# A change to a kernel

A Trainium2 kernel in Tile. Each change is traced through the code before it is run; then its result is given, and at the end why.

## The kernel

This version passes the check below. Lines that stand in the diff are not repeated here, as marked.

~~~python
from collections import deque
from contextlib import ExitStack
import concourse.bass as bass
import concourse.tile as tile
from concourse import mybir
from concourse.masks import make_identity, make_upper_triangular
from concourse._compat import with_exitstack
F32 = mybir.dt.float32
BF16 = mybir.dt.bfloat16
I32 = mybir.dt.int32
AF = mybir.ActivationFunctionType
ALU = mybir.AluOpType
AX = mybir.AxisListType
PSUM = bass.MemoryType.PSUM
P = 128
TS = 16
SC = 4
NS = 2
NH = 4
@with_exitstack
def kernel_body(
    ctx: ExitStack,
    tc: tile.TileContext,
    x: bass.AP,
    h0: bass.AP,
    w_ih: bass.AP,
    w_hh: bass.AP,
    b_ih: bass.AP,
    b_hh: bass.AP,
    w_gate: bass.AP,
    w_gate_up: bass.AP,
    w_down: bass.AP,
    w_sh_gate_up: bass.AP,
    w_sh_down: bass.AP,
    out: bass.AP,
):
    nc = tc.nc
    B, T, D = x.shape
    G3 = w_ih.shape[1]
    E = w_gate.shape[1]
    IM = w_down.shape[1]
    ISH = w_sh_down.shape[0]
    NQ = D // P
    NB = T // TS
    NSH = ISH // IM
    NF = IM // P
    assert B * TS == P and D == 512 and G3 == 3 * D and IM == 256 and ISH % IM == 0
    NTOK = B * T
    NT = (2 * NTOK - E) // P + E
    NM = NTOK // P
    NW = NQ + NF
    assert NT <= P and E * NW == 2 * 2 * 3 * NQ
    const = ctx.enter_context(tc.tile_pool(name="const", bufs=1))
    wts = ctx.enter_context(tc.tile_pool(name="wts", bufs=1))
# ... lines 55 to 115 stand in the diff
    seeds_n = const.tile([P, SC, P], F32, name="seeds_n")
    seed_hn = const.tile([P, P], F32, name="seed_hn")
    states = [const.tile([P, NQ, 32], F32, name=f"hT_{i}") for i in range(NH)]
    for st in [*seeds, seeds_n, seed_hn, *states]:
        nc.vector.memset(st, 0.0)
    tri = const.tile([P, P], BF16, name="tri")
    make_upper_triangular(nc, tri, val=1.0, diag=False)
    ones = const.tile([P, P], BF16, name="ones")
    nc.gpsimd.memset(ones, 1.0)
    before = const.tile([P, E, E], F32, name="before")
    upto = const.tile([P, E, E], F32, name="upto")
    nc.gpsimd.memset(before, 0.0)
    nc.gpsimd.memset(upto, 0.0)
    for e in range(E):
        if e:
            nc.gpsimd.memset(before[:, e, 0:e], 1.0)
        nc.gpsimd.memset(upto[:, e, 0 : e + 1], 1.0)
    def counting(name, n, base, step, channel):
        i = const.tile([P, n], I32, name=f"{name}_i")
        nc.gpsimd.iota(i, [[step, n]], base=base, channel_multiplier=channel)
        f = const.tile([P, n], F32, name=name)
        nc.vector.tensor_copy(f, i)
        return f
    part = counting("part", 1, 0, 0, 1)
    first_place = counting("first_place", E, 0, NTOK, 0)
    full = counting("full", NM, 0, P, 0)
    behind = counting("behind", 1, P - 1, 0, -1)
    ahead = counting("ahead", 1, 1 - P, 0, 1)
    row_of = counting("row_of", 1, 0, 0, 1)
    seq_i = const.tile([P, 1], I32, name="seq_i")
    nc.gpsimd.iota(seq_i, [[0, 1]], base=0, channel_multiplier=1)
    nc.vector.tensor_scalar(seq_i, seq_i, TS.bit_length() - 1, None, ALU.arith_shift_right)
    nc.vector.tensor_scalar(seq_i, seq_i, T - TS, None, ALU.mult)
# ... lines 149 to 154 stand in the diff
            dram.tile([4, B, TS, P], F32, name=f"gid_n_{i}"),
            dram.tile([4, B, TS, 2 * P], F32, name=f"gid_rz_{i}"),
# ... lines 157 to 177 stand in the diff
    lanes = we[:, 1, 1, 0:P].bitcast(I32)
# ... lines 179 to 217 stand in the diff
        def part(cols, last):
            issue(cols)
            if last and end is not None:
                end()
        return (
            MM,
            lambda: part(slice(0, D), True),
            [(MM / 2, lambda i=i: part(HALVES[i], i == 1)) for i in range(2)],
        )
    def project(k, g):
        box = {}
        def issue(q, cols):
            if q == 0 and cols.start == 0:
# ... lines 231 to 265 stand in the diff
        nT_of[c] = two.tile([P, SC, NQ, 32], F32, tag="nT", name=f"nT_{c}", bufs=1)
        nc.vector.transpose(
            nT_of[c].rearrange("p t q b -> p (t q b)"), seeds_n.rearrange("p t a -> p (t a)")
        )
    nT_of = {}
    def open_gate(n, g):
        if n >= T:
            return
# ... lines 274 to 293 stand in the diff
                    )
        def turned(g):
            gT = state.tile([P, NQ, 32], F32, tag=f"{g}T", name=f"{g}T_{n}")
            nc.vector.transpose(gT.rearrange("p a b -> p (a b)"), banks[g][:, 0:P])
            return gT[:, :, 0:B]
        def made(name):
            return state.tile([P, NQ, B], F32, tag=name, name=f"{name}_{n}")
        gr = turned("r")
        r = made("r")
        nc.scalar.activation(r, gr, AF.Sigmoid)
        open_gate(n + 1, "r")
        gn = turned("n")
        nt = made("nt")
        nc.vector.tensor_tensor(nt, gn, r, ALU.mult)
        open_gate(n + 1, "n")
        nc.vector.tensor_tensor(nt, nT_of[c][:, ts, :, 0:B], nt, ALU.add)
        nn = made("nn")
        nc.scalar.activation(nn, nt, AF.Tanh)
        gz = turned("z")
        z = made("z")
        nc.scalar.activation(z, gz, AF.Sigmoid)
        open_gate(n + 1, "z")
        hn = made("hn")
# ... lines 317 to 336 stand in the diff
        of_j = lg.unsqueeze(1).broadcast_to([P, E, E])
        of_e = lg.unsqueeze(2).broadcast_to([P, E, E])
        gt = two.tile([P, E, E], F32, tag="gt", name=f"gt_{k}", bufs=1)
        eq = two.tile([P, E, E], F32, tag="eq", name=f"eq_{k}", bufs=1)
        nc.vector.tensor_tensor(gt, of_j, of_e, ALU.is_gt)
        nc.vector.tensor_tensor(eq, of_j, of_e, ALU.is_equal)
        nc.vector.tensor_tensor(eq, eq, before, ALU.mult)
        nc.vector.tensor_tensor(gt, gt, eq, ALU.add)
        rank = two.tile([P, E], F32, tag="rank", name=f"rank_{k}")
        nc.vector.tensor_reduce(rank, gt, AX.X, ALU.add)
        rank_of[k] = rank
    def weigh(k):
        lg, rank = lg_of.pop(k), rank_of.pop(k)
        ch = two.tile([P, 2, E], F32, tag="ch", name=f"ch_{k}")
        for i in range(2):
            nc.vector.tensor_scalar(ch[:, i, :], rank, float(i), None, ALU.is_equal)
        any_ = two.tile([P, E], BF16, tag="any", name=f"any_{k}")
        nc.vector.tensor_tensor(any_, ch[:, 0, :], ch[:, 1, :], ALU.add)
        any_of[k] = any_
        gap8 = two.tile([P, E], F32, tag="gap8", name=f"gap8_{k}")
        nc.vector.tensor_tensor(gap8, ch[:, 0, :], ch[:, 1, :], ALU.subtract)
        nc.vector.tensor_tensor(gap8, gap8, lg, ALU.mult)
        gap = two.tile([P, 1], F32, tag="gap", name=f"gap_{k}")
        nc.vector.tensor_reduce(gap, gap8, AX.X, ALU.add)
        w2 = two.tile([P, 2], F32, tag="w2", name=f"w2_{k}")
        nc.scalar.activation(w2[:, 0:1], gap, AF.Sigmoid)
        nc.scalar.activation(w2[:, 1:2], gap, AF.Sigmoid, scale=-1.0)
        chosen[k] = ch
        weight_of[k] = w2
    def weigh_all(k):
        ch, w2 = chosen.pop(k), weight_of.pop(k)
        comb = said_0[:, :, 1]
        nc.vector.tensor_scalar(comb, ch[:, 0, :], w2[:, 0:1], None, ALU.mult)
        nc.vector.scalar_tensor_tensor(comb, ch[:, 1, :], w2[:, 1:2], comb, ALU.mult, ALU.add)
        nc.vector.tensor_scalar(
            said_0[:, :, 0], row_of.broadcast_to([P, E]), 0.0, None, ALU.add
        )
# ... lines 374 to 382 stand in the diff
            last = two.tile([P, E], F32, tag="last", name="last", bufs=1)
            nc.vector.tensor_scalar(last, any_, ahead, behind, ALU.mult, ALU.add)
            pl = two.tile([P, E], I32, tag="pl_0", name="pl_0", bufs=1)
            nc.vector.tensor_tensor(pl, place, last, ALU.add)
            nc.vector.tensor_copy(count, any_)
        else:
            ch, w2 = chosen.pop(k), weight_of.pop(k)
            nc.vector.tensor_tensor(ch, ch, place.unsqueeze(1).broadcast_to([P, 2, E]), ALU.mult)
            plf = two.tile([P, 2], F32, tag="plf", name=f"plf_{k}")
            nc.vector.tensor_reduce(plf, ch, AX.X, ALU.add)
            pl = two.tile([P, 2], I32, tag="pl", name=f"pl_{k}")
            nc.vector.tensor_copy(pl, plf)
            nc.vector.tensor_scalar(
                said[k % 2][:, :, 0], row_of.broadcast_to([P, 2]), float(k * TS), None, ALU.add
            )
            nc.vector.tensor_copy(said[k % 2][:, :, 1], w2)
            nc.vector.tensor_tensor(count, count, any_, ALU.add)
        places_of[k] = pl
    def enter(k, i):
        pl = places_of[k]
        nc.gpsimd.indirect_dma_start(
            out=listed.rearrange("r p v -> (r p) v"),
            out_offset=bass.IndirectOffsetOnAxis(ap=pl[:, i : i + 1], axis=0),
            in_=(said[k % 2] if k else said_0)[:, i, :],
# ... lines 407 to 419 stand in the diff
    def lay_tiles(part_no):
        if part_no == 0:
            ps = ps_mm.tile([P, E], F32, tag="mm", name="cntp")
# ... lines 423 to 429 stand in the diff
                full.unsqueeze(1).broadcast_to([P, E, NM]),
                ALU.is_gt,
            )
            nt = small([E], "nte")
            nc.vector.tensor_reduce(nt, more, AX.X, ALU.add)
            ee = small([E, E], "ee")
            nc.vector.tensor_tensor(ee, upto, nt.unsqueeze(1).broadcast_to([P, E, E]), ALU.mult)
            cum = small([E], "cum")
            nc.vector.tensor_reduce(cum, ee, AX.X, ALU.add)
            past = small([E], "past")
            nc.vector.tensor_scalar(past, cum, part, None, ALU.is_le)
            ex = small([1], "ex")
            nc.vector.tensor_reduce(ex, past, AX.X, ALU.add)
            spread = small([NT], "spread", BF16)
            nc.vector.tensor_scalar(spread, ident[:, 0:NT], ex, None, ALU.mult)
            nc.vector.tensor_tensor(past, past, nt, ALU.mult)
            no = small([1], "no")
            nc.vector.tensor_reduce(no, past, AX.X, ALU.add)
            nc.vector.tensor_tensor(no, part, no, ALU.subtract)
# ... lines 449 to 455 stand in the diff
                in_=listed.rearrange("r p v -> r (p v)"),
                in_offset=bass.IndirectOffsetOnAxis(ap=at, axis=0),
            )
            laid.update(spread=spread, got=got)
        elif part_no == 1:
            ps = ps_mm.tile([P, NT], F32, tag="mm", name="exp")
            nc.tensor.matmul(ps, ones, laid["spread"], start=True, stop=True)
            steer = small([NT], "steer", I32)
            nc.vector.tensor_scalar(steer, ps, float(E - 1), None, ALU.min)
            laid["steer"] = steer
        else:
            ps = for_transposes([2, P], "listp")
            for v in range(2):
                nc.tensor.transpose(ps[:, v, :], laid["got"][:, :, v], ident)
            row = small([NT], "row", I32)
            nc.vector.tensor_copy(row, ps[:, 0, 0:NT])
            share = small([NT], "share")
            nc.vector.tensor_copy(share, ps[:, 1, 0:NT])
            laid.update(row=row, share=share)
    po_of = {}
    def gated(ps, act):
        nc.scalar.activation(act, ps[:, 0:IM], AF.Sigmoid)
# ... lines 478 to 489 stand in the diff
        def turn():
# ... lines 491 to 565 stand in the diff
        if i < NT:
            xr_of[i] = xpool.tile([P, D], F32, tag="x", name=f"xr_{i}")
            nc.gpsimd.indirect_dma_start(
                out=xr_of[i],
                out_offset=None,
                in_=rows.rearrange("b t d -> (b t) d"),
                in_offset=bass.IndirectOffsetOnAxis(ap=laid["row"][:, i : i + 1], axis=0),
            )
    def tile_unit(i):
        box = {}
        def before_():
            ps = for_transposes([NQ, P], f"xrTp_{i}")
            xr = xr_of.pop(i)
            for q in range(NQ):
                nc.tensor.transpose(ps[:, q, :], xr[:, q * P : (q + 1) * P], ident)
            xrT = two.tile([P, NQ, P], F32, tag="xrT", name=f"xrT_{i}")
            nc.scalar.copy(xrT, ps)
            box["xrT"] = xrT
            fetch_rows(i + 2)
        def weights(w):
            if "e" not in box:
                box["e"] = nc.values_load(
                    laid["steer"][0:1, i : i + 1],
                    engines=(mybir.EngineType.PE,),
                    min_val=0,
# ... lines 591 to 597 stand in the diff
            if f == NF - 1:
                y = two.tile([P, D], F32, tag="y", name=f"y_{i}")
                nc.vector.tensor_scalar(
                    y, box["y"], laid["share"][:, i : i + 1], None, ALU.mult
                )
                nc.gpsimd.indirect_dma_start(
                    out=out.rearrange("b t d -> (b t) d"),
                    out_offset=bass.IndirectOffsetOnAxis(
                        ap=laid["row"][:, i : i + 1], axis=0
                    ),
                    in_=y,
                    in_offset=None,
                    compute_op=ALU.add,
                )
        return unit(
            f"t{i}",
            box,
            lambda q: box["xrT"][:, q, :],
# ... lines 616 to 696 stand in the diff
            step(n)
            if (n + 1) % SC == 0 and n + 1 < T:
                turn_seeds((n + 1) // SC)
                if (n + 1) // SC + NS - 1 < T // SC:
                    load_seeds((n + 1) // SC + NS - 1)
            for _, work in at.get(t, ()):
                work()
            if loads and (k < 2 or k == NB - 1 or t % 2):
                loads.popleft()()
# ... lines 706 to 748 stand in the diff
    "L0_ffn_w_gate", "L0_ffn_w_gate_up", "L0_ffn_w_down", "L0_ffn_w_sh_gate_up", "L0_ffn_w_sh_down",
]
_OUTS = [((8, 256, 512), "float32")]
def kernel(**inputs):
    import numpy as _np
    import concourse.bacc as _bacc
    import concourse.tile as _tile
    from concourse import mybir as _mybir
    from concourse.bass_utils import run_bass_kernel_spmd as _run
    nc = _bacc.Bacc("TRN2", target_bir_lowering=False, num_devices=1)
    arrays, args = {}, []
    for name in _INS:
        a = _np.ascontiguousarray(inputs[name])
        arrays[f"in_{name}_dram"] = a
        args.append(nc.dram_tensor(f"in_{name}_dram", a.shape, _mybir.dt.from_np(a.dtype), kind="ExternalInput").ap())
    for i, (shape, dtype) in enumerate(_OUTS):
        dt = _mybir.dt.from_np(_np.dtype(dtype))
        args.append(nc.dram_tensor(f"out_{i}_dram", shape, dt, kind="ExternalOutput").ap())
    with _tile.TileContext(nc) as tc:
        kernel_body(tc, *args)
    r = _run(nc, [arrays], core_ids=[0])
    return r.results[0]["out_0_dram"]
~~~

## The check

Each version is built for the chip and then run in the instruction-level simulator with its race detector on. The run must end, and the outputs must be finite and agree with the reference within bounds. A version can fail by a data race, a semaphore race, a deadlock, NaN or inf, wrong values, a read of memory that it has not written, or a refusal by the build. The simulator fills memory that was never written with NaN and refuses most reads of bytes that still belong to an earlier tile. Tile gives a tile its slot at its first write; tiles of one tag take their slots in the order in which the code first writes them, while other ready work may be reordered; a deadlock over slots is found when the kernel is built. The race detector takes semaphore waits and drains, with what follows from them, as order. Queue order serves between TensorE's matmuls and transposes, except in the row-tile case below; on another engine it does not order a compute instruction's write after an earlier compute instruction's read, whatever the distance. It also counts as data races, when nothing orders them, two engines on one PSUM bank and 32-partition quadrant, reads included; two matmuls from different row tiles of one tiling mode into one bank and quadrant; and two Pool instructions in which different Q7 cores both read or both write the same 16 partitions, the cores being counted from each operand's start partition. A wait on an engine's compute instruction covers its earlier compute instructions. Most reads of SBUF or PSUM bytes last written under another tensor's name are refused, padding included.

## Change 1, to the kernel above

~~~diff
--- before.py
+++ after.py
@@ -55,61 +55,74 @@
     xpool = ctx.enter_context(tc.tile_pool(name="xpool", bufs=3))
     state = ctx.enter_context(tc.tile_pool(name="state", bufs=1))
     two = ctx.enter_context(tc.tile_pool(name="two", bufs=2))
-    three = ctx.enter_context(tc.tile_pool(name="three", bufs=2))
+    three = ctx.enter_context(tc.tile_pool(name="three", bufs=3))
     dram = ctx.enter_context(tc.tile_pool(name="dram", bufs=1, space=bass.MemoryType.DRAM))
     ps_gru = ctx.enter_context(tc.tile_pool(name="ps_gru", bufs=1, space=PSUM))
     ps_mm = ctx.enter_context(tc.tile_pool(name="ps_mm", bufs=3, space=PSUM))
-    ps_t = ctx.enter_context(tc.tile_pool(name="ps_t", bufs=1, space=PSUM))
-    ps_o = ctx.enter_context(tc.tile_pool(name="ps_o", bufs=1, space=PSUM))
+    ps_o = ctx.enter_context(tc.tile_pool(name="ps_o", bufs=2, space=PSUM))
     ctx.enter_context(tc.manual_schedule())
     x_tiles = {}
-    def load_x(k, queue=nc.sync):
-        xt = xpool.tile([P, D], F32, tag="x", name=f"x_{k}")
-        queue.dma_start(xt, x[:, k * TS : (k + 1) * TS, :])
+    NG = 4
+    def by_turns(t_, k):
+        v = t_.rearrange("(g c) t (j m) -> j c t g m", c=2, j=4)[:, :, k * TS : (k + 1) * TS]
+        return [(slice(32 * j + TS * c, 32 * j + TS * (c + 1)), v[j, c]) for j in range(4) for c in range(2)]
+    def load_x(k, queues=(nc.sync,)):
+        xt = xpool.tile([P, NG, P], F32, tag="x", name=f"x_{k}")
+        for i, (ps, src) in enumerate(by_turns(x, k)):
+            queues[i % len(queues)].dma_start(xt[ps], src)
         x_tiles[k] = xt
-    load_x(0)
+    def by_state(w):
+        v = w.rearrange("(j q i) n -> j i q n", j=4, i=32)
+        return [(slice(32 * j, 32 * j + 32), v[j]) for j in range(4)]
+    load_x(0, (nc.sync, nc.scalar))
     we = wts.tile([P, E, NW, D], F32, name="we")
     wih = we[:, E - 2 : E].rearrange("p e w n -> p (e w n)").rearrange("p (q n) -> p q n", q=NQ)
     whh = we[:, E - 4 : E - 2].rearrange("p e w n -> p (e w n)").rearrange("p (q n) -> p q n", q=NQ)
-    for g in range(3):
-        nc.sync.dma_start(
-            wih[:, :, g * D : (g + 1) * D],
-            w_ih[:, g * D : (g + 1) * D].rearrange("(q p) n -> p q n", p=P),
-        )
     bias = const.tile([P, G3], F32, name="bias")
     bias_row = we[0:1, 0, 0:3].rearrange("p w n -> p (w n)")
+    bias_h = we[0:1, 0, 3:5].rearrange("p w n -> p (w n)")
     nc.scalar.dma_start(bias_row, b_ih.unsqueeze(0))
-    bias_h = we[0:1, 0, 3:5].rearrange("p w n -> p (w n)")
     nc.scalar.dma_start(bias_h, b_hh[0 : 2 * D].unsqueeze(0))
+    for g in range(3):
+        cols = slice(g * D, (g + 1) * D)
+        for ps, src in by_state(w_ih[:, cols]):
+            nc.sync.dma_start(wih[ps, :, cols], src)
     h = state.tile([P, NQ, 32], F32, name="h")
     nc.vector.memset(h, 0.0)
-    h0v = h0.rearrange("b (q j i) -> b j q i", q=NQ, j=4)
+    h0v = h0.rearrange("b (j q i) -> b j q i", q=NQ, j=4)
     for j in range(4):
         nc.scalar.dma_start(h[32 * j : 32 * j + B], h0v[:, j])
     load_x(1)
-    for q in range(NQ):
-        nc.sync.dma_start(whh[:, q, :], w_hh[q * P : (q + 1) * P, :])
-    wg = wts.tile([P, NQ, E], F32, name="wg")
+    for g in (0, 2, 1):
+        cols = slice(g * D, (g + 1) * D)
+        for ps, src in by_state(w_hh[:, cols]):
+            nc.sync.dma_start(whh[ps, :, cols], src)
+    wg = wts.tile([P, NQ, 32], F32, name="wg")
+    nc.vector.memset(wg, 0.0)
     wsu = [wts.tile([P, NQ, 2, IM], F32, name=f"wsu_{c}") for c in range(NSH)]
     wsd = [wts.tile([P, NF, D], F32, name=f"wsd_{c}") for c in range(NSH)]
     loads = deque()
-    def load(tile_, src):
-        loads.append(lambda: nc.gpsimd.dma_start(tile_, src))
+    def load(*parts):
+        def issue():
+            for tile_, src in parts:
+                nc.gpsimd.dma_start(tile_, src)
+        loads.append(issue)
     def load_shared():
-        load(wg, w_gate.rearrange("(q p) e -> p q e", p=P))
-        up = w_sh_gate_up.rearrange("(q p) (two c f) -> p q two c f", p=P, two=2, f=IM)
+        load(*((wg[ps, :, 0:E], src) for ps, src in by_state(w_gate)))
+        up = w_sh_gate_up.rearrange("d (two c f) -> two c d f", two=2, f=IM)
         down = w_sh_down.rearrange("(c f p) n -> c p f n", p=P, f=NF)
         for c in range(NSH):
             for two_i in range(2):
-                for q in range(0, NQ, 2):
-                    load(wsu[c][:, q : q + 2, two_i, :], up[:, q : q + 2, two_i, c, :])
+                parts = [(wsu[c][ps, :, two_i, :], src) for ps, src in by_state(up[two_i, c])]
+                load(*parts[:2])
+                load(*parts[2:])
             for f in range(NF):
-                load(wsd[c][:, f, :], down[c][:, f, :])
+                load((wsd[c][:, f, :], down[c][:, f, :]))
     def load_expert(e):
         for q in range(NQ):
-            load(we[:, e, q, :], w_gate_up[e, q * P : (q + 1) * P, :])
+            load((we[:, e, q, :], w_gate_up[e, q * P : (q + 1) * P, :]))
         for f in range(NF):
-            load(we[:, e, NQ + f, :], w_down[e, f * P : (f + 1) * P, :])
+            load((we[:, e, NQ + f, :], w_down[e, f * P : (f + 1) * P, :]))
     ident = const.tile([P, P], F32, name="ident")
     make_identity(nc, ident)
     seeds = [const.tile([P, SC, 2 * P], F32, name=f"seeds_{i}") for i in range(NS)]
@@ -149,6 +162,10 @@
     nc.vector.tensor_tensor(row_of, row_of, seq_i, ALU.add)
     said_0 = const.tile([P, E, 2], F32, name="said_0")
     said = [const.tile([P, 2, 2], F32, name=f"said_{i}") for i in range(1, 3)]
+    sel = const.tile([P, E], F32, name="sel")
+    nc.vector.tensor_reduce(
+        sel, ident.rearrange("p (q x) -> p x q", q=4)[:, 0:E, :], AX.X, ALU.add
+    )
     gi = const.tile([P, 4, 3, P], F32, name="gi")
     gi_dram = [
         [
@@ -157,21 +174,17 @@
         ]
         for i in range(NB)
     ]
+    nc.vector.tensor_tensor(bias_row[:, 0 : 2 * D], bias_row[:, 0 : 2 * D], bias_h, ALU.add)
     one = we[0:1, 2, 0, 0:P]
     nc.vector.memset(one, 1.0)
     def spread_bias(g):
         ps = ps_mm.tile([P, D], F32, tag="mm", name=f"biasp_{g}")
         cols = slice(g * D, (g + 1) * D)
-        nc.tensor.matmul(ps, one, bias_row[:, cols], start=True, stop=(g == 2))
-        if g < 2:
-            nc.tensor.matmul(ps, one, bias_h[:, cols], start=False, stop=True)
+        nc.tensor.matmul(ps, one, bias_row[:, cols], start=True, stop=True)
         nc.scalar.copy(bias[:, cols], ps)
-    b_hn = b_hh[2 * D : G3].rearrange("(q j i) -> j q i", q=NQ, j=4)
+    b_hn = b_hh[2 * D : G3].rearrange("(j m) -> j m", j=4)
     for j in range(4):
-        nc.gpsimd.dma_start(
-            seed_hn[32 * j : 32 * j + B].rearrange("p (q i) -> p q i", i=32),
-            b_hn[j].partition_broadcast(B),
-        )
+        nc.gpsimd.dma_start(seed_hn[32 * j : 32 * j + B], b_hn[j].partition_broadcast(B))
     rows = dram.tile([B, T, D], F32, name="rows")
     listed = dram.tile([E * NM + 1, P, 2], F32, name="listed")
     vacant = we[:, 1, 0].rearrange("p (l v) -> p l v", v=2)[:, 0:P]
@@ -179,39 +192,39 @@
     nc.gpsimd.iota(lanes, [[T, B], [1, TS]], base=0, channel_multiplier=0)
     nc.vector.memset(vacant[:, :, 1], 0.0)
     nc.vector.tensor_copy(vacant[:, :, 0], lanes)
-    nc.gpsimd.dma_start(listed[0 : E * NM], vacant)
-    nc.gpsimd.dma_start(listed[E * NM : E * NM + 1], vacant[0:1])
+    load((listed[0 : E * NM], vacant), (listed[E * NM : E * NM + 1], vacant[0:1]))
     banks = {g: ps_gru.tile([P, D], F32, name=f"ps_{g}") for g in "rnz"}
     for bank in banks.values():
         nc.tensor.matmul(
             bank[:, 0:P], seeds[0][:, 0, 0:P], seeds[0][:, 0, 0:P], start=True, stop=True
         )
     xT_of = {}
-    by_groups = [True]
     spare = deque()
     def for_transposes(shape, name):
-        if by_groups[0]:
-            return ps_t.tile([P, *shape], F32, tag="tp", name=name)
         spare.rotate(-1)
         n = shape[0] * (shape[1] if len(shape) > 1 else 1)
         bank = spare[0][:, 0:n]
         return bank if len(shape) == 1 else bank.rearrange("p (a b) -> p a b", b=shape[1])
     def transpose_x(k):
-        ps = for_transposes([NQ, P], f"xTp_{k}")
-        for q in range(NQ):
-            nc.tensor.transpose(ps[:, q, :], x_tiles[k][:, q * P : (q + 1) * P], ident)
-        xT = two.tile([P, NQ, P], F32, tag="xrT", name=f"xT_{k}")
-        nc.scalar.copy(xT, ps)
+        xT = two.tile([P, NG, NQ, 32], F32, tag="xrT", name=f"xT_{k}")
+        nc.vector.transpose(
+            xT.rearrange("p g q s -> p (g q s)"), x_tiles.pop(k).rearrange("p g m -> p (g m)")
+        )
         xT_of[k] = xT
-        x_tiles.pop(k)
         if k + 2 < NB:
             load_x(k + 2)
     def multiply(ps, lhs, rhs, start, stop):
-        for c in range(4) if by_groups[0] else (slice(0, P),):
-            rows_ = slice(32 * c, 32 * c + 32) if by_groups[0] else c
+        for c in range(4):
             nc.tensor.matmul(
-                ps[rows_], lhs[:, rows_], rhs, start=start, stop=stop, skip_group_check=True
-            )
+                ps[32 * c : 32 * c + 32],
+                lhs(c),
+                rhs,
+                start=start,
+                stop=stop,
+                skip_group_check=True,
+            )
+    def columns(t_):
+        return lambda c: t_[:, 32 * c : 32 * c + 32]
     MM, TR = 0.86, 0.12
     HALVES = (slice(0, D // 2), slice(D // 2, D))
     def matmul_piece(issue, end=None):
@@ -231,35 +244,36 @@
                 box["ps"] = ps_mm.tile([P, D], F32, tag="mm", name=f"gip_{k}_{g}")
             multiply(
                 box["ps"][:, cols],
-                xT_of[k][:, q, :],
+                lambda c: xT_of[k][:, c, q, :],
                 wih[:, q, g * D + cols.start : g * D + cols.stop],
                 start=(q == 0 and cols.start == 0),
                 stop=(q == NQ - 1 and cols.stop == D),
             )
         def end():
             nc.vector.tensor_tensor(
-                gi[:, :, g, :].rearrange("p j (q i) -> p j q i", i=32),
-                box["ps"].rearrange("p (q j i) -> p j q i", j=4, i=32),
-                bias[:, g * D : (g + 1) * D].rearrange("p (q j i) -> p j q i", j=4, i=32),
+                gi[:, :, g, :],
+                box["ps"].rearrange("p (j m) -> p j m", j=4),
+                bias[:, g * D : (g + 1) * D].rearrange("p (j m) -> p j m", j=4),
                 ALU.add,
             )
             if g > 0:
                 to = gi_dram[k][g % 2].rearrange("j b t n -> (b t) j n")
+                projected.add((k, "rzn"[g]))
                 if g == 1:
                     nc.sync.dma_start(to.rearrange("p j (a n) -> p j a n", a=2), gi[:, :, 0:2, :])
                 else:
                     nc.sync.dma_start(to, gi[:, :, 2, :])
-                    projected.add(k)
         return [
             matmul_piece(lambda cols, q=q: issue(q, cols), end if q == NQ - 1 else None)
             for q in range(NQ)
         ]
     projected = set()
-    def load_seeds(c):
+    def load_seeds(c, of="nz"):
         k, o = divmod(c * SC, TS)
-        assert k in projected
         steps = slice(o, o + SC)
-        for tile_, src in zip((seeds_n, seeds[c % NS]), gi_dram[k]):
+        for g in of:
+            assert (k, g) in projected
+            tile_, src = (seeds_n, gi_dram[k][0]) if g == "n" else (seeds[c % NS], gi_dram[k][1])
             for j in range(4):
                 nc.sync.dma_start(tile_[32 * j : 32 * j + B], src[j, :, steps, :])
     def turn_seeds(c):
@@ -274,20 +288,22 @@
         c, t = divmod(n, SC)
         src = {"r": seeds[c % NS][:, t, 0:P], "z": seeds[c % NS][:, t, P : 2 * P], "n": seed_hn}
         nc.scalar.copy(banks[g][:, 0:P], src[g])
-    whh_v = whh.rearrange("p q (a j i) -> p q a j i", j=4, i=32)
+    whh_v = whh.rearrange("p q (a j m) -> p q a j m", a=3, j=4)
     hc_of = {}
+    def hc_of_block(k):
+        return hc_of[k // 2][:, NG * (k % 2) : NG * (k % 2) + NG]
     def step(n):
         k, t = divmod(n, TS)
         c, ts = divmod(n, SC)
         hT, new = states[n % NH], states[(n + 1) % NH][:, :, 0:B]
         for g, bank in banks.items():
-            lo = "rzn".index(g) * NQ
+            a = "rzn".index(g)
             for q in range(NQ):
                 for j in range(4):
                     nc.tensor.matmul(
-                        bank[32 * j : 32 * j + B, 0:P].rearrange("p (a i) -> p a i", i=32),
+                        bank[32 * j : 32 * j + B, 0:P],
                         hT[:, q, 0:B],
-                        whh_v[:, q, lo : lo + NQ, j, :],
+                        whh_v[:, q, a, j, :],
                         start=False,
                         stop=(q == NQ - 1),
                         skip_group_check=True,
@@ -317,20 +333,29 @@
         nc.vector.tensor_tensor(hn, hT[:, :, 0:B], nn, ALU.subtract)
         nc.vector.tensor_tensor(hn, z, hn, ALU.mult)
         nc.vector.tensor_tensor(new, nn, hn, ALU.add)
-        if t == 0:
-            hc_of[k] = two.tile([P, NQ, P], F32, tag="hc", name=f"hc_{k}")
+        if t == 0 and k % 2 == 0:
+            hc_of[k // 2] = two.tile([P, 2 * NG, NQ, 32], F32, tag="hc", name=f"hc_{k // 2}")
         nc.gpsimd.tensor_copy(
-            hc_of[k].rearrange("p q (b t) -> p q b t", t=TS)[:, :, :, t], new
+            hc_of_block(k).rearrange("p g q (c t) -> p q g c t", t=TS)[:, :, :, :, t],
+            new.rearrange("p q (g c) -> p q g c", c=2),
         )
     lg_of, rank_of, any_of, places_of, chosen, weight_of = {}, {}, {}, {}, {}, {}
     count = const.tile([P, E], BF16, name="count")
     def choose(k):
-        hc = hc_of[k]
-        ps = ps_mm.tile([P, E], F32, tag="mm", name=f"lgp_{k}")
+        hc = hc_of_block(k)
+        ps = ps_mm.tile([P, P + E], F32, tag="mm", name=f"lgp_{k}")
         for q in range(NQ):
-            nc.tensor.matmul(ps, hc[:, q, :], wg[:, q, :], start=(q == 0), stop=(q == NQ - 1))
+            nc.tensor.matmul(
+                ps[32 * q : 32 * q + 32, 0:P], wg[:, q, :], hc[:, :, q, :], start=True, stop=True
+            )
+        parts = two.tile([P, P], F32, tag="parts", name=f"parts_{k}", bufs=1)
+        nc.scalar.copy(parts, ps[:, 0:P])
+        lg_of[k] = ps, parts
+    def sum_logits(k):
+        ps, parts = lg_of[k]
+        multiply(ps[:, P : P + E], columns(parts), sel, start=True, stop=True)
         lg = two.tile([P, E], F32, tag="lg", name=f"lg_{k}")
-        nc.scalar.copy(lg, ps)
+        nc.scalar.copy(lg, ps[:, P : P + E])
         lg_of[k] = lg
     def order_experts(k):
         lg = lg_of[k]
@@ -374,9 +399,9 @@
     def give_places(k):
         any_ = any_of.pop(k)
         ps = ps_mm.tile([P, E], F32, tag="mm", name=f"posp_{k}")
-        nc.tensor.matmul(ps, tri, any_, start=True, stop=(k == 0))
+        multiply(ps, columns(tri), any_, start=True, stop=(k == 0))
         if k:
-            nc.tensor.matmul(ps, ones, count, start=False, stop=True)
+            multiply(ps, columns(ones), count, start=False, stop=True)
         place = two.tile([P, E], F32, tag="place", name=f"place_{k}")
         nc.vector.tensor_tensor(place, ps, first_place, ALU.add)
         if k == 0:
@@ -407,13 +432,12 @@
             in_offset=None,
         )
     def send_rows(k):
-        hc = hc_of[k]
-        ps = for_transposes([D], f"hrp_{k}")
-        for q in range(NQ):
-            nc.tensor.transpose(ps[:, q * P : (q + 1) * P], hc[:, q, :], ident)
-        hr = two.tile([P, D], F32, tag="y", name=f"hr_{k}")
-        nc.scalar.copy(hr, ps)
-        nc.sync.dma_start(rows[:, k * TS : (k + 1) * TS, :], hr)
+        hr = two.tile([P, NG, P], F32, tag="y", name=f"hr_{k}")
+        nc.vector.transpose(
+            hr.rearrange("p g m -> p (g m)"), hc_of_block(k).rearrange("p g q s -> p (g q s)")
+        )
+        for ps, dst in by_turns(rows, k):
+            nc.sync.dma_start(dst, hr[ps])
     laid = {}
     def small(shape, tag, dtype=F32):
         return two.tile([P, *shape], dtype, tag=tag, name=tag, bufs=1)
@@ -423,7 +447,7 @@
             nc.tensor.matmul(ps, ones, count, start=True, stop=True)
             cnt = small([E], "cnt")
             nc.vector.tensor_copy(cnt, ps)
-            more = small([E, NM], "more")
+            more = small([E, NM], "parts")
             nc.vector.tensor_tensor(
                 more,
                 cnt.unsqueeze(2).broadcast_to([P, E, NM]),
@@ -449,7 +473,7 @@
             nc.vector.scalar_tensor_tensor(no, ex, float(NM), no, ALU.mult, ALU.add)
             at = small([1], "at", I32)
             nc.vector.tensor_scalar(at, no, float(E * NM), None, ALU.min)
-            got = small([P, 2], "got")
+            got = small([P, 2], "nT")
             nc.gpsimd.indirect_dma_start(
                 out=got.rearrange("i p v -> i (p v)"),
                 out_offset=None,
@@ -478,12 +502,12 @@
         nc.vector.tensor_tensor(act, ps[:, 0:IM], act, ALU.mult)
         nc.vector.tensor_tensor(act, ps[:, IM : 2 * IM], act, ALU.mult)
     def unit(name, box, lhs, w_up, w_down_, done, before_):
-        def up(q, cols):
-            if q == 0 and cols.start == 0:
+        def up(q):
+            if q == 0:
                 box["ps"] = ps_mm.tile([P, 2 * IM], F32, tag="mm", name=f"gu_{name}")
-            nc.tensor.matmul(
-                box["ps"], lhs(q), w_up(q), start=(q == 0), stop=(q == NQ - 1)
-            )
+            nc.tensor.matmul(box["ps"], lhs(q), w_up(q), start=(q == 0), stop=(q == NQ - 1))
+            if q == NQ - 1:
+                up_end()
         def up_end():
             box["act"] = three.tile([P, IM], F32, tag="act", name=f"act_{name}")
             gated(box["ps"], box["act"])
@@ -491,75 +515,67 @@
             ps = for_transposes([NF, P], f"actTp_{name}")
             for f in range(NF):
                 nc.tensor.transpose(ps[:, f, :], box["act"][:, f * P : (f + 1) * P], ident)
-            actT = two.tile([P, NF, P], F32, tag="actT", name=f"actT_{name}")
+            actT = two.tile([P, NF, P], F32, tag="again", name=f"actT_{name}")
             nc.scalar.copy(actT, ps)
             box["actT"] = actT
-        def down(f, cols):
-            done(f, cols, box["actT"][:, f, :], w_down_(f)[:, cols])
+        def down(f):
+            done(f, box["actT"][:, f, :], w_down_(f))
         return (
-            [(NQ * TR, before_)] if before_ else [],
-            [
-                matmul_piece(lambda cols, q=q: up(q, cols), up_end if q == NQ - 1 else None)
-                for q in range(NQ)
-            ],
-            [(NF * TR, turn)],
-            [matmul_piece(lambda cols, f=f: down(f, cols)) for f in range(NF)],
-        )
-    def into_block(k, order, n):
-        def done(f, cols, lhs, rhs):
-            first = order == 0 and f == 0 and cols.start == 0
-            if first:
-                po_of[k] = ps_o.tile([P, D], F32, tag="po", name=f"po_{k}")
-            last = order == n - 1 and f == NF - 1 and cols.stop == D
-            multiply(po_of[k][:, cols], lhs, rhs, start=first, stop=last)
-            if last:
-                xt = again.pop(k)
-                nc.vector.tensor_tensor(xt, po_of.pop(k), xt, ALU.add)
-                nc.sync.dma_start(out[:, k * TS : (k + 1) * TS, :], xt)
-        return done
+            [before_],
+            [lambda q=q: up(q) for q in range(NQ)],
+            [turn],
+            [lambda f=f: down(f) for f in range(NF)],
+        )
     again = {}
     def load_again(k):
         again[k] = two.tile([P, D], F32, tag="again", name=f"again_{k}")
         nc.sync.dma_start(again[k], x[:, k * TS : (k + 1) * TS, :])
-    def shared_unit(k, c, n):
+    def shared_unit(m, u, n):
+        c, f = divmod(u, NF)
         box = {}
-        def up(m, qs):
-            if m == 0 and qs[0] == 0:
-                box["ps"] = ps_mm.tile([P, 2 * NF, P], F32, tag="mm", name=f"gu_s{c}_{k}")
-            two_i, f = divmod(m, NF)
+        def up(two_i, qs):
+            if two_i == 0 and qs[0] == 0:
+                box["ps"] = ps_mm.tile([P, 2, 2 * P], F32, tag="mm", name=f"gu_s{u}_{m}")
             for q in qs:
                 for g in range(4):
                     fs = slice(f * P + 32 * g, f * P + 32 * g + 32)
                     nc.tensor.matmul(
-                        box["ps"][32 * g : 32 * g + 32, m, :],
+                        box["ps"][32 * g : 32 * g + 32, two_i, :],
                         wsu[c][:, q, two_i, fs],
-                        hc_of[k][:, q, :],
-                        start=(m == 0 and q == 0),
+                        hc_of[m][:, :, q, :],
+                        start=(two_i == 0 and q == 0),
                         stop=(q == NQ - 1),
                         skip_group_check=True,
                     )
-            if m == 2 * NF - 1 and qs[-1] == NQ - 1:
-                box["act"] = three.tile([P, NF, P], F32, tag="act", name=f"act_s{c}_{k}")
-                gated(box["ps"].rearrange("p m t -> p (m t)"), box["act"].rearrange("p f t -> p (f t)"))
-        def up_piece(m):
+            if two_i == 1 and qs[-1] == NQ - 1:
+                box["act"] = three.tile([P, 2 * P], F32, tag="act", name=f"act_s{u}_{m}")
+                gated(box["ps"].rearrange("p two t -> p (two t)"), box["act"])
+        def up_piece(two_i):
             half = NQ // 2
             parts = (range(half), range(half, NQ))
             return (
                 MM,
-                lambda: up(m, range(NQ)),
-                [(MM / 2, lambda qs=qs: up(m, qs)) for qs in parts],
-            )
-        into = into_block(k, c, n)
+                lambda: up(two_i, range(NQ)),
+                [(MM / 2, lambda qs=qs: up(two_i, qs)) for qs in parts],
+            )
+        def down(b, cols):
+            k = 2 * m + b
+            if u == 0 and cols.start == 0:
+                po_of[k] = ps_o.tile([P, D], F32, tag="po", name=f"po_{k}")
+            multiply(
+                po_of[k][:, cols],
+                columns(box["act"][:, b * P : (b + 1) * P]),
+                wsd[c][:, f, cols],
+                start=(u == 0 and cols.start == 0),
+                stop=(u == n - 1 and cols.stop == D),
+            )
+            if u == n - 1 and cols.stop == D:
+                xt = again.pop(k)
+                nc.vector.tensor_tensor(xt, po_of.pop(k), xt, ALU.add)
+                nc.sync.dma_start(out[:, k * TS : (k + 1) * TS, :], xt)
         return (
-            [],
-            [up_piece(m) for m in range(2 * NF)],
-            [],
-            [
-                matmul_piece(
-                    lambda cols, f=f: into(f, cols, box["act"][:, f, :], wsd[c][:, f, cols])
-                )
-                for f in range(NF)
-            ],
+            [up_piece(two_i) for two_i in range(2)],
+            [matmul_piece(lambda cols, b=b: down(b, cols)) for b in range(2)],
         )
     xr_of = {}
     def fetch_rows(i):
@@ -591,7 +607,7 @@
                     max_val=E - 1,
                 )
             return we[:, bass.ds(box["e"], 1), w, :].rearrange("p o n -> p (o n)")
-        def done(f, cols, lhs, rhs):
+        def done(f, lhs, rhs):
             if f == 0:
                 box["y"] = ps_mm.tile([P, D], F32, tag="mm", name=f"yp_{i}")
             nc.tensor.matmul(box["y"], lhs, rhs, start=(f == 0), stop=(f == NF - 1))
@@ -616,81 +632,86 @@
             lambda q: weights(q),
             lambda f: weights(NQ + f),
             done,
-            before_=before_,
+            before_,
         )
     queue = deque()
     under_way = {"up": None, "turn": None}
-    def feed(stages):
+    down_later = deque()
+    def feed_shared(m, u):
+        up, down = shared_unit(m, u, NSH * NF)
+        queue.extend(up)
+        down_later.append(down)
+        if len(down_later) > 2:
+            queue.extend(down_later.popleft())
+    def run_tile(stages):
         last, oldest = under_way["up"], under_way["turn"]
         ups = last[1] if last else []
-        if ups:
-            queue.extend(stages[0] if stages else [])
-        queue.extend(ups[: NQ // 2])
-        queue.extend(oldest[2] if oldest else [])
-        queue.extend(ups[NQ // 2 :])
-        queue.extend(oldest[3] if oldest else [])
-        if not ups:
-            queue.extend(stages[0] if stages else [])
+        for work in [
+            *(stages[0] if stages else []),
+            *ups[: NQ // 2],
+            *(oldest[2] if oldest else []),
+            *ups[NQ // 2 :],
+            *(oldest[3] if oldest else []),
+        ]:
+            work()
         under_way.update(up=stages, turn=last)
-    def feed_at_once(stages):
-        assert not stages[0] and under_way["up"] is None
-        under_way["up"] = stages
-        feed(None)
-    def fill():
-        while queue:
-            queue.popleft()[1]()
     transpose_x(0)
+    nc.vector.transpose(states[0].rearrange("p q b -> p (q b)"), h.rearrange("p q i -> p (q i)"))
     for g in range(3):
         pieces = project(0, g)
         for piece in pieces[:-1]:
             piece[1]()
         spread_bias(g)
         pieces[-1][1]()
-    nc.vector.transpose(states[0].rearrange("p q b -> p (q b)"), h.rearrange("p q i -> p (q i)"))
-    for c in range(NS):
-        load_seeds(c)
-        if c == 0:
-            turn_seeds(0)
-    for g in banks:
-        open_gate(0, g)
+        if g > 0:
+            load_seeds(0, "nzn"[g])
+    turn_seeds(0)
+    load_seeds(1)
     load_shared()
     projections = deque()
-    projections.append((NQ * TR, lambda: transpose_x(1)))
+    projections.append((0, lambda: transpose_x(1)))
     for k in range(1, NB):
         for g in range(3):
             projections.extend(project(k, g))
             if g == 1 and k + 1 < NB:
-                projections.append((NQ * TR, lambda k=k: transpose_x(k + 1)))
-    PROJECT = 12 * MM + NQ * TR
-    for _ in range(1 + 2 * NQ):
+                projections.append((0, lambda k=k: transpose_x(k + 1)))
+    for _ in range(1 + NQ):
         projections.popleft()[1]()
+    for g in banks:
+        open_gate(0, g)
     for k in range(NB):
         at = {}
         def when(t, cost, work):
             at.setdefault(t, []).append((cost, work))
         if k > 0:
-            steps_ = ((choose, 0.95), (order_experts, 0), (weigh, 0), (give_places, 0.1), (send_rows, 0.5))
+            steps_ = (
+                (choose, 0.25), (sum_logits, 0.25), (order_experts, 0), (weigh, 0),
+                (give_places, 0.25), (send_rows, 0),
+            )
             for t, (f, cost) in enumerate(steps_):
                 when(t, cost, lambda f=f, k=k: f(k - 1))
             if k == 1:
-                when(3, 0, lambda k=k: weigh_all(k - 1))
+                when(4, 0, lambda k=k: weigh_all(k - 1))
             for i in range(2 if k > 1 else E):
-                when(i + 4, 0, lambda k=k, i=i: enter(k - 1, i))
-            when(6, 0, lambda k=k: load_again(k - 1))
+                when(5 + i if k > 1 else 5 + 4 * i // 3, 0, lambda k=k, i=i: enter(k - 1, i))
+        if k > 1 and k % 2:
+            for b in (3, 2):
+                when(6, 0, lambda k=k, b=b: load_again(k - b))
         if k == 2:
             for e in range(E - 4):
                 load_expert(e)
         if k == NB - 1:
             for e in (E - 2, E - 1):
                 load_expert(e)
-        quota = 2.6 * PROJECT if k == 0 else sum(p[0] for p in projections) / max(1, NB - 1 - k)
+        quota = 33 * MM if k < 2 else sum(p[0] for p in projections) / max(1, NB - 1 - k)
         while projections and quota > 0:
             quota -= projections[0][0]
             queue.append(projections.popleft())
         assert k == NB - 1 or len(projections) <= 13 * (NB - 2 - k), "the next block's are made"
-        if k > 0:
-            for c in range(NSH):
-                feed_at_once(shared_unit(k - 1, c, NSH))
+        if k > 1:
+            half = NSH * NF // 2
+            for u in range(half):
+                feed_shared(k // 2 - 1, half * (k % 2) + u)
         over = 0.0
         for t in range(TS):
             n = k * TS + t
@@ -706,43 +727,47 @@
             later_on = sum(cost for s, pieces in at.items() if s >= t for cost, _ in pieces)
             room = (sum(p[0] for p in queue) + later_on) / (TS - t) - over
             room -= sum(cost for cost, _ in at.get(t, ()))
-            while queue and room > 0.25 * MM:
+            while queue and (room > 0.25 * MM or queue[0][0] == 0):
                 if len(queue[0]) > 2 and room < 0.75 * MM:
                     queue.extendleft(reversed(queue.popleft()[2]))
                 piece = queue.popleft()
                 piece[1]()
                 room -= piece[0]
             over = -room if t < TS - 1 else 0.0
-        fill()
-    by_groups[0] = False
+        while queue:
+            queue.popleft()[1]()
     spare.extend(banks.values())
     k = NB - 1
-    load_again(k)
     assert not loads
     for e in (E - 4, E - 3):
         load_expert(e)
     routing = [
-        (0, choose), (0, order_experts), (0, weigh), (4 * MM, give_places),
-        (4 * MM, lambda k: enter(k, 0)), (4 * MM, lambda k: enter(k, 1)), (6 * MM, send_rows),
-        (7 * MM, lambda k: lay_tiles(0)), (12 * MM, lambda k: lay_tiles(1)),
-        (20 * MM, lambda k: lay_tiles(2)),
-        (20 * MM, lambda k: fetch_rows(0)), (20 * MM, lambda k: fetch_rows(1)),
+        (0, choose), (MM, sum_logits), (2 * MM, order_experts), (2 * MM, weigh), (5 * MM, give_places),
+        (5 * MM, lambda k: enter(k, 0)), (5 * MM, lambda k: enter(k, 1)), (6 * MM, send_rows),
+        (7 * MM, lambda k: lay_tiles(0)), (8 * MM, lambda k: load_again(k - 1)),
+        (8 * MM, load_again), (14 * MM, lambda k: lay_tiles(1)),
+        (22 * MM, lambda k: lay_tiles(2)),
+        (22 * MM, lambda k: fetch_rows(0)), (22 * MM, lambda k: fetch_rows(1)),
     ]
-    for c in range(NSH):
-        feed_at_once(shared_unit(k, c, NSH))
+    for u in range(NSH * NF):
+        feed_shared(k // 2, u)
+    while down_later:
+        queue.extend(down_later.popleft())
     spent = 0.0
     while queue or routing:
         while routing and (spent >= routing[0][0] or not queue):
             routing.pop(0)[1](k)
-        piece = queue.popleft()
-        piece[1]()
-        spent += piece[0]
+        if queue:
+            piece = queue.popleft()
+            piece[1]()
+            spent += piece[0]
         if loads:
             loads.popleft()()
     assert not loads
-    for u in [*(tile_unit(i) for i in range(NT)), None, None]:
-        feed(u)
-        fill()
+    for i in range(NT):
+        run_tile(tile_unit(i))
+    for _ in range(2):
+        run_tile(None)
     assert not any(under_way.values())
 _INS = [
     "x", "cond_2048", "L0_cond_W_ih", "L0_cond_W_hh", "L0_cond_b_ih", "L0_cond_b_hh",
~~~

### Trace

1. The diff, in order.
- Pools: `three` goes from 2 to 3 bufs, `ps_t` is dropped, `ps_o` goes from 1 to 2.
- `x` is loaded by `by_turns`. `w_ih`, `w_hh`, `w_gate` and `w_sh_gate_up` are loaded by `by_state`, h0 by `h0v` in the same (j q i) order. `wg` is padded to 32 columns. `load` takes several parts.
- New `sel`. `bias_h` is added on Vector. `seed_hn` uses the (j m) order. The `listed` fill moves into `loads`.
- `transpose_x` and `send_rows` use Vector transposes. `multiply` takes a callable.
- `load_seeds` runs per gate. `hc` holds two blocks. `choose` is split by `sum_logits`.
- Tags `parts`, `nT` and `again` are shared with `more`, `got` and `actT`.
- Shared units cover block pairs. `down_later`, `run_tile`, the quotas and the final routing are new.

2. PSUM banks: `ps_gru` 3 + `ps_mm` 3 + `ps_o` 2 = 8, the whole of PSUM. `for_transposes` now always takes `spare`. Its callers (`lay_tiles(2)`, `before_`, `turn`) run after `spare.extend(banks.values())`, so no rotation of an empty deque is used.

3. NSH from the old tail: its `queue.popleft()` was unconditional, so more than 20 pieces had to exist. The old total was 2 + 4·NSH + 2·(NSH−1), which needs NSH of at least 4. With NSH=4 there are n=8 units, half=4.

4. SBUF in bytes, tiles padded to 32.
- wts: 98304+32768+16384+512 = 147968.
- const: bias 6144, gi 6144, seeds 8192+2048+512, states 2048, ident 512, four 256 tiles, small ones about 700: 27296.
- xpool 6144; state 2688; three 3072.
- two: hc 8192, xrT, y and again 4096 each, nT 2048, parts 512, the rest about 2336: 25376.
- Total 212544, against about 212,800. It fits by a few hundred bytes on this count, thinly. Separate `got` and `actT` tags would have exceeded it.

5. Index order of the state. `by_state` puts d=(j q i) at partition 32j+i, group q. `h0v` is "(j q i)", and the block transpose gives `states[32j+i, q, b]`. The gate output `bank[32j+b, m]` takes column `a, j, m` of `whh_v`. Its block transpose gives partition 32j+i, group q for m=32q+i. This is consistent.

6. x: partition 32j+16c+t, free (g, m), holds x[2g+c, t, 128j+m]. The transpose gives xT[32j+i, g, q, s], s=16c+t. `xT_of[k][:, c, q, :]` to rows 32c gives token 16b+t with b=2c+s//16, which is what `gi_dram` expects as "(b t)". Partitions 0–127 are all covered by eight DMAs of 16. The two sides of each DMA are [16,4,128].

7. Bias: r and z get b_ih+b_hh through the in-place add, n gets b_ih, and `seed_hn` carries b_hn per (j, m). `bias_row` is read after the add in code order. Sums agree with the old ones.

8. hc: the copy has out [P,4,4,2] and in [P,4,4,2]. hc_2 is first written at k=4, t=0 into hc_0's slot. Readers of hc_0 are `choose` and `send_rows` of blocks 0 and 1, at k=1 and k=2, and ups of m=0, fed at k=2,3 and flushed by `while queue:`. Downs read only `act`. No slot cycle.

9. Logits: `choose` writes four quadrants with start=True, full K. `parts[32q+e, tok]` holds one partial per q; the padded columns are zero by the memset of `wg`. `sel[p,x]` is 1 where p%32==x, so `sum_logits` adds four partials. Does its start=True destroy unread data? It clears bits only, and the scalar copy of 0:P feeds `parts`, which this matmul reads. Bank order is thereby closed.

10. Matmul shapes: the moving operand `hc[:, :, q, :]` is [P,4,32] against an output [32,128], and [P,8,32] against [32,256]. Counts match (128, 256), within 512. The Trainium skill does not say whether a builder wants equal ranks; the earlier code did rearrange the bank output. This stays a small open risk.

11. Shared groups: `box["ps"]` is 2×256 fp32, one bank. start is set at two_i=0, q=0 only; the other half meets clear bits and overwrites, as the Trainium skill's PSUM page describes. `po` behaves alike for its two column halves, b=0 and b=1 having own banks.

12. act slots: order up(u), down(u−2), up(u+1). At the act_u write, u−2 and u−1 live: three slots. act_{u+1} takes u−2's after its down was issued. No deadlock.

13. again: k=3, t=6 loads 0 and 1; m=0's last down runs in k=4; k=5 loads 2 and 3. At the end, up0, down(m6,u6), up1, down(m6,u7) make 8 pieces, popping 12 and 13; `(8 * MM, ...load_again(k - 1))` fires no earlier. Float rounding could only fire it after piece 8 or later. `actT` takes the tag after blocks 14 and 15 are done.

14. Seeds: block k+1 is needed at t=11 of k. Blocks 0 and 1 take 34 pieces each beyond the first 4, since float rounding leaves the quota of `33 * MM` just above 0 after 33; then about 8.3 per block. At k=14 about 8 remain, first in a queue of about 24 paced over 16 steps, so they finish near t=6. Start: z is loaded after g=1, n after g=2, `turn_seeds(0)` before `load_seeds(1)`. Asserts hold.

15. loads: 1 listed + 1 + 24 = 26, drained within k=0,1 (32 steps). `vacant` in expert 1 is sent first, before k=2's expert loads. wih's slots are reloaded at k=15, after all projections. The final 12 drain over 36 pieces.

16. ps_mm: lgp lives from t=0 to t=1 while about two pieces run, at most one new tile. `nT` reused by `got`: the last step's reads precede. `enter` for k=1 reaches t=5+28//3=14. `said_0` is filled at t=4.

17. `run_tile`: before_i, the first half of ups(i−1), turn(i−2), the other half of ups(i−1), downs(i−2). xrT needs 2, act 1, x rows 2; two trailing calls drain. `hr[32j+16c+t, g, m]` to `by_turns(rows, k)` restores natural d order for the experts.

18. Weighing: no certain fault was found. The riskiest new access is the reuse of `again` at the end, closed by the eight pieces before the 8·MM entry. Residual risks are the thin SBUF margin and operand ranks. The forecast is a pass.

Verdict before the run: it passes the check (chance of passing: 81 in 100).

### Result

The version passed the check. It also gave the right result on a Trainium2 chip.

## Why change 1 passed

A near version deadlocked:

~~~text
DeadlockException: Deadlock detected!
Tile again_14_24281 (needed by I-24282, InstDMACopy from kernel.py::532) is waiting for a slot of tag 'again' of pool 'two' (bufs=2); all of that tag's slots are held by again_12_23505, again_13_23507.
If the tiles on a line above must be live at the same time, raise bufs= for their tag or give some of them another tag.
  line 793, in kernel: with _tile.TileContext(nc) as tc:
~~~

From that version to this one:

~~~diff
--- before.py
+++ after.py
@@ -739,6 +739,4 @@
     spare.extend(banks.values())
     k = NB - 1
-    for b in range(2):
-        load_again(k - 1 + b)
     assert not loads
     for e in (E - 4, E - 3):
@@ -747,5 +745,6 @@
         (0, choose), (MM, sum_logits), (2 * MM, order_experts), (2 * MM, weigh), (5 * MM, give_places),
         (5 * MM, lambda k: enter(k, 0)), (5 * MM, lambda k: enter(k, 1)), (6 * MM, send_rows),
-        (7 * MM, lambda k: lay_tiles(0)), (14 * MM, lambda k: lay_tiles(1)),
+        (7 * MM, lambda k: lay_tiles(0)), (8 * MM, lambda k: load_again(k - 1)),
+        (8 * MM, load_again), (14 * MM, lambda k: lay_tiles(1)),
         (22 * MM, lambda k: lay_tiles(2)),
         (22 * MM, lambda k: fetch_rows(0)), (22 * MM, lambda k: fetch_rows(1)),
~~~

The tightest place is tag `again`, two slots in pool `two`, across the late downs. `if len(down_later) > 2:` leaves the last two downs of each block pair pending. After block 15, units 6 and 7 of pair 6 are still owed, so `again_12` and `again_13` are unread.

The first eight pieces queued are two ups, two downs of unit 6, two ups, then two downs of unit 7. Pieces 7 and 8 run `xt = again.pop(k)` for 12 and 13. `(8 * MM, ...load_again(k - 1))` and `(8 * MM, load_again)` cannot fire before eight pieces of cost `MM` are spent, so the new tiles are first written after the adds that read the old ones.

The near version called `load_again(k - 1 + b)` straight after `spare.extend(banks.values())`, ahead of all eight. Its message says `again_14` waits while `again_12` and `again_13` hold both slots. Those calls are the lines that differ. The rule comes from the task's statement and the message, together with this kernel's `tc.manual_schedule()`, which keeps each engine to the written order: a tag's tiles are first written in code order, and under that schedule a later tile needs a slot that readers queued behind it cannot free.

The trace in hindsight. The forecast was right. Step 13 decided it: it counted the eight pieces, placed the pops of 12 and 13 in them, and named the entry that keeps the loads behind. Recounted: the SBUF sum of 212544 bytes leaves a few hundred of about 212,800; 26 load entries drain in 32 steps; 36 final pieces cover 12 loads; 108 remaining projection pieces over 13 blocks give about 8.3. The result settles the two doubts of step 18, the thin SBUF margin and the operand ranks of step 10. Step 3 took NSH=4 from a lower bound, since the input shapes are not printed. Step 16's "at most one new tile" is an estimate of pacing, not a count.

To carry over. When a change delays the last consumers of a two-slot tag past a loop boundary, count the queued pieces up to each pop and check that the next first write of that tag comes after them in code order.
